# A change to a kernel

A Trainium2 kernel in Tile for eight cores. Each change is traced through the code before it is run; then its result is given, and at the end why.

## The inputs

From the reference program:

~~~python
kernel_name = 'mk_seq_preln_d1_jaxref_r8_52768e'
~~~

The reference program's inputs, by name, type and shape, before any split over the cores:

~~~text
L0_attn_x: bfloat16 [2, 1024, 128]
L0_attn_Wq: bfloat16 [128, 128]
L0_attn_bq: bfloat16 [128]
L0_attn_Wk: bfloat16 [128, 128]
L0_attn_bk: bfloat16 [128]
L0_attn_Wv: bfloat16 [128, 128]
L0_attn_bv: bfloat16 [128]
L0_attn_Wp: bfloat16 [128, 128]
L0_attn_bp: bfloat16 [128]
L0_attn_rel_bias_table: bfloat16 [32, 16]
L0_ffn_Wr: bfloat16 [128, 8]
L0_ffn_norm_w: bfloat16 [8, 128]
L0_ffn_Wg: bfloat16 [8, 128, 256]
L0_ffn_Wu: bfloat16 [8, 128, 256]
L0_ffn_Wd: bfloat16 [8, 256, 128]
L0_ffn_f_norm: bfloat16 [128]
L0_ffn_fWg: bfloat16 [128, 64]
L0_ffn_fWu: bfloat16 [128, 64]
L0_ffn_fWd: bfloat16 [64, 128]
~~~

## The kernel

This version passes the check below. Parts that the changes do not touch are left out, as marked.

~~~python
import math
import ml_dtypes
import numpy as np
import concourse.bass as bass
from concourse import mybir
from concourse.kernels.custom_comms.mesh import tile_mesh_einops_device
F32 = mybir.dt.float32
FR = mybir.dt.float32r
BF = mybir.dt.bfloat16
AF = mybir.ActivationFunctionType
OP = mybir.AluOpType
GROUPS = [list(range(8))]
SCALE = 1.0 / math.sqrt(8.0)
NEAR = 240
QK2_MAX = (66.0 / SCALE) ** 2
TABLE_MAX = 6.0 / (2 * SCALE)
def input_shard_spec():
    cols = ("core_b", "hbm")
    return {
        "L0_attn_x": ("core_a", None, None),
        "L0_attn_Wq": (None, cols),
        "L0_attn_Wk": (None, cols),
        "L0_attn_Wv": (None, cols),
        "L0_attn_bq": (cols,),
        "L0_attn_bk": (cols,),
        "L0_attn_rel_bias_table": (None, cols),
    }
def _bucket(n):
    n = np.maximum(n, 0)
    ns = np.maximum(n, 1).astype(np.float32)
    big = 16 + (np.log(ns / np.float32(16)) / np.float32(math.log(8.0)) * np.float32(16)).astype(np.int32)
    return np.where(n < 16, n, np.minimum(big, 31))
# ... lines 33 to 41 left out
    eye = np.eye(128, dtype=np.float32)
# ... lines 43 to 59 left out
def kernel(tc, ins, outs):
    with tc.manual_schedule():
        _body(tc, ins, outs)
def _body(tc, ins, outs):
# ... lines 64 to 71 left out
    scr = nc.dram_tensor("toep", [4, 128 + NEAR], BF, kind="Internal")
    scr2 = nc.dram_tensor("toep_full", [4, 2047], BF, kind="Internal")
    A = lambda n: ins["L0_attn_" + n]
    M = lambda n: ins["L0_ffn_" + n]
    x = A("x")
    out = outs[0]
    V, S, G, T = nc.vector, nc.scalar, nc.gpsimd, nc.tensor
    AX = mybir.AxisListType.X
# ... lines 80 to 87 left out
    ):
        xn_ = [wk.tile([128, 4, 128], BF, name=f"x{v}") for v in range(2)]
        xsrc = lambda v: x[0, 512 * v:512 * v + 512, :].rearrange("(j p) c -> p j c", p=128)
        ident = cp.tile([128, 128], BF, name="ident")
        w = cp.tile([128, 96], BF, name="w")
        taug = cp.tile([33, 4], BF, name="taug")
        t31 = cp.tile([1, 4], BF, name="t31")
        oh = cp.tile([33, 128 + NEAR], BF, name="oh")
        bqk = cp.tile([128, 64], BF, name="bqk")
        cs = cp.tile([128, 8, 16], F32, name="cs")
        c2 = cp.tile([128, 768], BF, name="c2")
        rev_t = cp.tile([128, 128], BF, name="rev_t")
# ... lines 100 to 109 left out
        G.dma_start(out=taug[0:32, :], in_=A("rel_bias_table")[:, :])
        nc.sync.dma_start(out=cs[:], in_=c_cs[:, :, :])
        G.dma_start(out=t31[:], in_=A("rel_bias_table")[31:32, :])
# ... lines 113 to 115 left out
        avg = cp.tile([128, 128], BF, name="avg")
        V.memset(avg[:], 1.0 / 128)
        warm = cp.tile([1, 1], F32, name="warm")
        V.memset(warm[:], 0.0)
        S.preload_act_table_set("natural_log_exp_and_others")
        S.activation(out=warm[:], in_=warm[:], func=AF.Exp)
        ones = cp.tile([1, 128], BF, name="ones")
        V.memset(ones[:], 1.0)
        mones = cp.tile([1, 128], BF, name="mones")
        V.memset(mones[:], -1.0)
        Qn = wk.tile([128, 8, 4, 32], BF, name="Qn")
        Kn = wk.tile([128, 8, 4, 32], BF, name="Kn")
        V.memset(Qn[:].rearrange("p j a c -> p (j a) c")[:, :, 24:32], 0.0)
        V.memset(Kn[:].rearrange("p j a c -> p (j a) c")[:, :, 24:32], 0.0)
        Vx = cp.tile([128, 8, 4, 36], FR, name="Vx")
        pwe3 = cp.tile([128, 3], F32, name="pwe3")
        G.memset(pwe3[:, 0:2], -0.5)
        G.memset(pwe3[:, 2:3], 0.5)
        ebase = cp.tile([128, 8], F32, name="ebase")
# ... lines 135 to 137 left out
        G.memset(bass.AP(tensor=v0.tensor, offset=v0.offset + 32, ap=[v0.ap[0], [144, 8], [37, 4]]), 1.0)
        vfr = Vx[:]
        wc = wk.tile([128, 96], F32, name="wc")
        whl = cp.tile([128, 2, 96], BF, name="whl")
        def centre():
            wm = pms.tile([128, 96], F32, name="wm", tag="ms")
            T.matmul(wm[:], lhsT=avg[:], rhs=w[:], start=True, stop=True)
            V.tensor_tensor(out=wc[:], in0=w[:], in1=wm[:], op=OP.subtract)
            V.tensor_copy(out=whl[:, 0, :], in_=wc[:])
            V.tensor_tensor(out=whl[:, 1, :], in0=wc[:], in1=whl[:, 0, :], op=OP.subtract)
        QT = cp.tile([128, 1024], BF, name="QT")
        KT = cp.tile([128, 1024], BF, name="KT")
        xT = wk.tile([128, 8, 128], BF, name="xT")
        L = [dict(), dict()]
        def ln_stats(v, js=range(4)):
            d = L[v]
            if "st" not in d:
                d["st"] = wk.tile([128, 4, 6], F32, name=f"st{v}")
            for j in js:
                V.bn_stats(out=d["st"][:, j, :], in_=xn_[v][:, j, :])
        def ln_rstd(v):
            d = L[v]
            st = d["st"]
            dm = wk.tile([128, 4], F32, name=f"dm{v}")
            sv = wk.tile([128, 4], F32, name=f"sv{v}")
            rs = wk.tile([128, 4], F32, name=f"rs{v}")
            V.tensor_tensor(out=dm[:], in0=st[:, :, 1], in1=st[:, :, 4], op=OP.subtract)
            V.tensor_tensor(out=sv[:], in0=st[:, :, 2], in1=st[:, :, 5], op=OP.add)
            V.tensor_tensor(out=dm[:], in0=dm[:], in1=dm[:], op=OP.mult)
            V.tensor_scalar(out=sv[:], in0=sv[:], scalar1=1.0 / 128, scalar2=1e-5, op0=OP.mult, op1=OP.add)
            V.scalar_tensor_tensor(out=sv[:], in0=dm[:], scalar=0.25, in1=sv[:], op0=OP.mult, op1=OP.add)
            lv = wk.tile([128, 4], F32, name=f"lv{v}")
            S.activation(out=lv[:], in_=sv[:], func=AF.Ln)
            S.activation(out=rs[:], in_=lv[:], func=AF.Exp, scale=-0.5)
            d["rs"] = rs
        def ln_xT(v, eng):
            xps = psc.tile([128, 4, 128], BF, name=f"xps{v}", tag="sc")
            for j in range(4):
                T.transpose(out=xps[:, j, :], in_=xn_[v][:, j, :], identity=ident[:])
            if eng is S:
                S.copy(out=xT[:, 4 * v:4 * v + 4, :], in_=xps[:])
            else:
                V.tensor_copy(out=xT[:, 4 * v:4 * v + 4, :], in_=xps[:])
        def ln_proj(v):
            pj = (pms if v else psc).tile([128, 4, 128], F32, name=f"pj{v}", tag="ms" if v else "sc")
            pqk = pj[:].rearrange("p j c -> p (j c)")[:, 0:256].rearrange("p (j c) -> p j c", c=64)
            pv_ = pj[:].rearrange("p j c -> p (j c)")[:, 256:384].rearrange("p (j c) -> p j c", c=32)
            for j in range(4):
                for s_ in range(2):
                    T.matmul(pqk[:, j, :], lhsT=xT[:, 4 * v + j, :], rhs=whl[:, s_, 0:64], start=s_ == 0 and j == 0, stop=False)
                    T.matmul(pv_[:, j, :], lhsT=xT[:, 4 * v + j, :], rhs=whl[:, s_, 64:96], start=False, stop=s_ == 1 and j == 3)
            L[v]["pqk"], L[v]["pv"] = pqk, pv_
        def rope_bias(v, eng, eng0=None):
            J0 = 4 * v
            csv = cs[:, J0:J0 + 4, :]
            tb = lambda lo, hi: csv[:, :, lo:hi].unsqueeze(2).to_broadcast([128, 4, 8, hi - lo])
            bc = wk.tile([128, 4, 8, 8], F32, name=f"bc{v}")
            bt = wk.tile([128, 4, 8, 8], F32, name=f"bt{v}")
            bv_ = bqk[:].rearrange("p (h d) -> p h d", d=8).unsqueeze(1)
            (eng0 or eng).tensor_tensor(out=bc[:], in0=bv_.to_broadcast([128, 4, 8, 8]), in1=tb(0, 8), op=OP.mult)
            eng.tensor_tensor(out=bt[:, :, :, 0:4], in0=bv_[:, :, :, 4:8].to_broadcast([128, 4, 8, 4]), in1=tb(8, 12), op=OP.mult)
            eng.tensor_tensor(out=bt[:, :, :, 4:8], in0=bv_[:, :, :, 0:4].to_broadcast([128, 4, 8, 4]), in1=tb(12, 16), op=OP.mult)
            eng.tensor_tensor(out=bc[:], in0=bc[:], in1=bt[:], op=OP.add)
            L[v]["bc"] = bc
        def rope(v):
            d = L[v]
            pqk, rs = d["pqk"], d["rs"]
            csr = wk.tile([128, 4, 16], F32, name=f"csr{v}")
            V.tensor_tensor(out=csr[:], in0=cs[:, 4 * v:4 * v + 4, :], in1=rs[:].unsqueeze(2).to_broadcast([128, 4, 16]), op=OP.mult)
            tb = lambda lo, hi: csr[:, :, lo:hi].unsqueeze(2).to_broadcast([128, 4, 8, hi - lo])
            q4 = pqk.rearrange("p j (h d) -> p j h d", d=8)
            m1 = wk.tile([128, 4, 8, 8], F32, name=f"m1{v}")
            m2 = wk.tile([128, 4, 8, 8], F32, name=f"m2{v}")
            V.tensor_tensor(out=m1[:], in0=q4, in1=tb(0, 8), op=OP.mult)
            V.tensor_tensor(out=m2[:, :, :, 0:4], in0=q4[:, :, :, 4:8], in1=tb(8, 12), op=OP.mult)
            V.tensor_tensor(out=m2[:, :, :, 4:8], in0=q4[:, :, :, 0:4], in1=tb(12, 16), op=OP.mult)
            V.tensor_tensor(out=m1[:], in0=m1[:], in1=m2[:], op=OP.add)
            d["m1"] = m1
        def rope_end(v):
            d = L[v]
            m1 = d["m1"]
            rp = wk.tile([128, 2, 4, 32], F32, name=f"rp{v}")
            V.tensor_tensor(
                out=rp[:].rearrange("p q j c -> p j q c"),
                in0=m1[:].rearrange("p j (q a) d -> p j q (a d)", q=2),
                in1=d["bc"][:].rearrange("p j (q a) d -> p j q (a d)", q=2), op=OP.add)
            d["rp"] = rp
        def v_evac(v):
            V.tensor_tensor(
                out=bass.AP(tensor=vfr.tensor, offset=vfr.offset + 576 * v, ap=[vfr.ap[0], [144, 4], [44, 4], [1, 8]]),
                in0=L[v]["pv"].rearrange("p j (a d) -> p j a d", d=8),
                in1=L[v]["rs"][:].unsqueeze(2).unsqueeze(3).to_broadcast([128, 4, 4, 8]), op=OP.mult)
        def hilo(v, qc, kc, mid=None):
            J0 = 4 * v
            rp = L[v]["rp"]
            q_r = rp[:, 0].rearrange("p j (a d) -> p (j a) d", d=8)
            k_r = rp[:, 1].rearrange("p j (a d) -> p (j a) d", d=8)
            qv = Qn[:, J0:J0 + 4].rearrange("p j a (s d) -> p (j a) s d", d=8)
            kv = Kn[:, J0:J0 + 4].rearrange("p j a (s d) -> p (j a) s d", d=8)
            kc(out=kv[:, :, 0:2, :], in_=k_r.unsqueeze(2).to_broadcast([128, 16, 2, 8]))
            qc(out=qv[:, :, 0:3:2, :], in_=q_r.unsqueeze(2).to_broadcast([128, 16, 2, 8]))
            v_evac(v)
            if mid:
                mid()
            V.tensor_tensor(out=qv[:, :, 1, :], in0=q_r, in1=qv[:, :, 0, :], op=OP.subtract)
            V.tensor_tensor(out=kv[:, :, 2, :], in0=k_r, in1=kv[:, :, 0, :], op=OP.subtract)
        def qkT0(mid):
            qps = psc.tile([128, 4, 128], BF, name="qps", tag="sc")
            kps = psc.tile([128, 4, 128], BF, name="kps", tag="sc")
            for j in range(4):
                T.transpose(out=qps[:, j, :], in_=Qn[:, j].rearrange("p a c -> p (a c)"), identity=ident[:])
            for j in range(4):
                T.transpose(out=kps[:, j, :], in_=Kn[:, j].rearrange("p a c -> p (a c)"), identity=ident[:])
            V.tensor_copy(out=QT[:, 0:512], in_=qps[:].rearrange("p j t -> p (j t)"))
            S.copy(out=KT[:, 0:512], in_=kps[:].rearrange("p j t -> p (j t)"))
            mid()
        qkb = []
        def qT1():
            both = pms.tile([128, 2, 4, 128], BF, name="qk_ps", tag="ms")
            qkb.append(both)
            for j in range(4):
                T.transpose(out=both[:, 0, j, :], in_=Qn[:, 4 + j].rearrange("p a c -> p (a c)"), identity=ident[:])
            V.tensor_copy(out=QT[:, 512:1024], in_=both[:, 0].rearrange("p j t -> p (j t)"))
        def kT1():
            both = qkb[0]
            for j in range(4):
                T.transpose(out=both[:, 1, j, :], in_=Kn[:, 4 + j].rearrange("p a c -> p (a c)"), identity=ident[:])
            V.tensor_copy(out=KT[:, 512:1024], in_=both[:, 1].rearrange("p j t -> p (j t)"))
        hank = wk.tile([128, 4, NEAR], BF, name="hank")
        EB = cp.tile([128, 4, NEAR], F32, name="EB")
        fsbt = []
        def toeplitz():
            fps = ppv.tile([4, 128 + NEAR], F32, name="fps", tag="pv")
            T.matmul(fps[:], lhsT=taug[:], rhs=oh[:], start=True, stop=True)
            fsb = wk.tile([4, 128 + NEAR], BF, name="fsb")
            fsbt.append(fsb)
            S.copy(out=fsb[:], in_=fps[:])
            nc.sync.dma_start(out=scr[:, :], in_=fsb[:])
            sa = scr[:, :]
            nc.sync.dma_start(out=hank[:], in_=bass.AP(tensor=sa.tensor, offset=0, ap=[[1, 128], [128 + NEAR, 4], [1, NEAR]]))
        epst = [None, None]
        def near_factor(h, step):
            if step == 0:
                eps_ = ppv.tile([128, 2, NEAR], F32, name=f"eps{h}", tag="pv")
                epst[h] = eps_
                T.matmul(eps_[:], lhsT=rev, rhs=hank[:, 2 * h:2 * h + 2, :], start=True, stop=False)
                T.matmul(eps_[:], lhsT=mones[:], rhs=t31[:, 2 * h:2 * h + 2].unsqueeze(2).to_broadcast([1, 2, NEAR]), start=False, stop=True)
            else:
                S.activation(out=EB[:, 2 * h:2 * h + 2, :], in_=epst[h][:], func=AF.Exp, scale=SCALE)
        def spin(n):
            d = psc.tile([128, 2, 512], F32, name=f"spin{len(spins)}", tag="sc")
            spins.append(d)
            for _ in range(n):
                T.matmul(d[:, 0, 0:128], lhsT=ident[:], rhs=ident[:], start=True, stop=True)
        spins = []
        ln_stats(0)
        ln_rstd(0)
        ln_xT(0, S)
        toeplitz()
        spin(4)
        centre()
        spin(6)
        rope_bias(0, G, V)
        ln_stats(1, [0])
        ln_proj(0)
        ln_xT(1, S)
        spin(4)
        ln_proj(1)
        rope(0)
        rope_end(0)
        spin(14)
        hilo(0, S.copy, G.tensor_copy, mid=lambda: ln_stats(1, [1]))
        ln_stats(1, [2, 3])
        rope_bias(1, G)
        qkT0(lambda: ln_rstd(1))
        pid = nc.sync.partition_id()
        eye = cp.tile([128, 128], F32, name="eye")
        wp = cp.tile([128, 128], BF, name="wp")
        bvb = cp.tile([128, 1], BF, name="bvb")
        bpr = cp.tile([1, 128], BF, name="bpr")
        xs = wk.tile([128, 8, 32], BF, name="xs")
        nc.sync.dma_start(out=c2[:], in_=c_2[:, 128:896])
        nc.sync.dma_start(out=xs[:], in_=x[0, :, :].rearrange("(i p) c -> p i c", p=128)[:, :, bass.ds((pid % 4) * 32, 32)])
        nc.sync.dma_start(out=eye[:], in_=c_eye[:, :])
        nc.sync.dma_start(out=wp[:], in_=A("Wp")[:, :])
        nc.sync.dma_start(out=bvb[:], in_=A("bv")[:].unsqueeze(1))
        nc.sync.dma_start(out=bpr[:], in_=A("bp")[:].unsqueeze(0))
        wr_b = cp.tile([128, 8], BF, name="wr_b")
        nc.sync.dma_start(out=wr_b[:], in_=M("Wr")[:, :])
        nwt = cp.tile([128, 9], BF, name="nwt")
        nc.sync.dma_start(out=nwt[:, 0:8], in_=M("norm_w")[:, :].rearrange("e c -> c e"))
        nc.sync.dma_start(out=nwt[:, 8:9], in_=M("f_norm")[:].unsqueeze(1))
        wgu_r = wk.tile([128, 8, 2, 256], BF, name="wgu_r")
        fgu_r = wk.tile([128, 2, 64], BF, name="fgu_r")
        wd = cp.tile([128, 8, 2, 128], BF, name="wd")
        fwd = cp.tile([64, 128], BF, name="fwd")
# ... lines 334 to 339 left out
        smask = cp.tile([128, 8], F32, name="smask")
        nc.sync.dma_start(out=smask[:], in_=c_sm[bass.ds(pid, 1), :].to_broadcast([128, 8]))
        wgu = cp.tile([128, 8, 2, 256], BF, name="wgu")
        fgu = cp.tile([128, 2, 64], BF, name="fgu")
        nwf = cp.tile([128, 9], F32, name="nwf")
        wr = cp.tile([128, 8], F32, name="wr")
        xrc = wk.tile([128, 2, 128], F32, name="xrc")
        xrx = wk.tile([128, 8, 32], BF, name="xrx")
        ohb = wk.tile([128, 2, 8], BF, name="ohb")
        bvm = wk.tile([128, 128], BF, name="bvm")
        def x_exchange():
            tile_mesh_einops_device(tc, xrx[:], xs[:], rearrange="R (t S) i c -> S (i t) R c", replica_groups=GROUPS)
        def small_consts():
            G.tensor_copy(out=bvm[:], in_=bvb[:].to_broadcast([128, 128]))
            G.tensor_copy(out=wr[:], in_=wr_b[:])
            G.tensor_copy(out=nwf[:], in_=nwt[:])
        def scale_w(e):
            V.tensor_scalar(out=wgu[:, e], in0=wgu_r[:, e], scalar1=nwf[:, e:e + 1], scalar2=None, op0=OP.mult)
            if e == 7:
                V.tensor_scalar(out=fgu[:], in0=fgu_r[:], scalar1=nwf[:, 8:9], scalar2=None, op0=OP.mult)
        def residual():
            rr = pms.tile([128, 2, 128], F32, name="rr", tag="ms")
            for v in range(2):
                T.matmul(rr[:, v, :], lhsT=bvm[:], rhs=wp[:], start=True, stop=False)
                T.matmul(rr[:, v, :], lhsT=ones[:], rhs=bpr[:], start=False, stop=False)
                for b in range(2):
                    T.matmul(rr[:, v, :], lhsT=sel(v, b), rhs=xrx[:, 4 * b:4 * b + 4, :].rearrange("p r c -> p (r c)"), start=False, stop=b == 1)
            V.tensor_copy(out=xrc[:], in_=rr[:])
# ... lines 368 to 384 left out
        def scores(m):
            if m >= len(pairs):
                return
            d = pairs[m]
            for pr in range(2):
                d["s"][pr] = psc.tile([128, 2, 512], F32, name=f"s{d['nm']}_{pr}", tag="sc")
            nI = len(d["items"])
            for k, (J, qs, wdt, off) in enumerate(d["items"]):
                for a in range(4):
                    T.matmul(d["s"][a // 2][:, a % 2, off:off + wdt], lhsT=KT[32 * a:32 * a + 32, 128 * J:128 * J + 128],
                             rhs=QT[32 * a:32 * a + 32, qs:qs + wdt], start=k == 0, stop=k == nI - 1, tile_position=(32 * a, 0))
        def expo(m, pr):
            d = pairs[m]
            P = pp.tile([128, 2, 512], FR, name=f"P{d['nm']}_{pr}", tag="P")
            d["P"][pr] = P
            S.activation(out=P[:, :, 0:d["tot"]], in_=d["s"][pr][:, :, 0:d["tot"]], func=AF.Exp, scale=SCALE)
        def near(m, pr, eng):
            d = pairs[m]
            for (J, qs, wdt, off) in d["items"]:
                u0 = qs - 128 * J
                nw = min(NEAR - u0, wdt)
                if nw > 0:
                    sl = d["P"][pr][:, :, off:off + nw]
                    eng.tensor_tensor(out=sl, in0=sl.bitcast(F32), in1=EB[:, 2 * pr:2 * pr + 2, u0:u0 + nw], op=OP.mult)
        def pvmm(m, prs=(0, 1)):
            if m < 0:
                return
            d = pairs[m]
            if d["first"] and 0 in prs:
                pvt[d["v"]] = ppv.tile([36, 512], F32, name=f"pv{d['v']}", tag="pv")
            pv = pvt[d["v"]]
            c0 = d["c0"]
            for pr in prs:
                for k, (J, qs, wdt, off) in enumerate(d["items"]):
                    for i in range(2):
                        T.matmul(pv[:, qs - c0:qs - c0 + wdt], lhsT=Vx[:, J, 2 * pr + i, :], rhs=d["P"][pr][:, i, off:off + wdt],
                                 start=d["first"] and pr == 0 and i == 0 and k == 0, stop=d["last"] and pr == 1 and i == 1 and k == len(d["items"]) - 1)
        yrt = [None, None]
        ysbt = [None, None]
        def y_evac(v):
            pv = pvt[v]
            ysb = wk.tile([36, 512], F32, name=f"ysb{v}")
            ysbt[v] = ysb
            V.tensor_copy(out=ysb[:, 0:256], in_=pv[:, 0:256])
            if v:
                S.copy(out=ysb[:, 256:512], in_=pv[:, 256:512])
            else:
                V.tensor_copy(out=ysb[:, 256:512], in_=pv[:, 256:512])
        def y_out(v):
            ysb = ysbt[v]
            yt = pms.tile([128, 4, 36], F32, name=f"yt{v}", tag="ms")
            for i in range(4):
                T.transpose(out=yt[:, i, :], in_=ysb[:, 128 * i:128 * i + 128], identity=eye[0:36, 0:36])
            rec = wk.tile([128, 4, 4], F32, name=f"rec{v}")
            V.reciprocal(out=rec[:], in_=yt[:, :, 32:36])
            yn = wk.tile([128, 4, 32], F32, name=f"yn{v}")
            V.tensor_tensor(
                out=yn[:].rearrange("p i (a d) -> p i a d", d=8), in0=yt[:, :, 0:32].rearrange("p i (a d) -> p i a d", d=8),
                in1=rec[:].unsqueeze(3).to_broadcast([128, 4, 4, 8]), op=OP.mult)
            V.copy_predicated(out=yn[:].rearrange("p i c -> p (i c)"), mask=bad[:].to_broadcast([128, 128]),
                              data=yfb[:, 4 * v:4 * v + 4, :].rearrange("p i c -> p (i c)"))
            yr = wk.tile([64, 8, 32], F32, name=f"yr{v}")
            tile_mesh_einops_device(tc, yr[:], yn[:], rearrange="R (t S) i c -> S (i t) R c", replica_groups=GROUPS)
            yrt[v] = yr
        mx = wk.tile([128, 2, 2], F32, name="mx")
        m3 = wk.tile([128, 3], F32, name="m3")
        G.memset(m3[:], 0.0)
        bad = wk.tile([128, 1], mybir.dt.int32, name="bad")
        yfb = cp.tile([128, 8, 32], F32, name="yfb")
        G.memset(yfb[:], 0.0)
        def guard_sq(v):
            sq = wk.tile([128, 256], F32, name=f"sq{v}")
            rpf = L[v]["rp"][:].rearrange("p q j c -> p (q j c)")
            G.tensor_tensor(out=sq[:], in0=rpf, in1=rpf, op=OP.mult)
            L[v]["sq"] = sq
        def guard_max(v):
            n2 = wk.tile([128, 32], F32, name=f"n2{v}")
            V.reduce_sum(out=n2[:], in_=L[v]["sq"][:].rearrange("p (n d) -> p n d", d=8), axis=AX)
            V.reduce_max(out=mx[:, v, :], in_=n2[:].rearrange("p (q n) -> p q n", q=2), axis=AX)
        def guard_all():
            V.tensor_tensor(out=m3[:, 0:2], in0=mx[:, 0, :], in1=mx[:, 1, :], op=OP.max)
            V.tensor_reduce(out=m3[0:32, 2:3], in_=taug[0:32, :], axis=AX, op=OP.max, apply_absolute_value=True)
            mt = pms.tile([3, 128], F32, name="mt", tag="ms")
            T.transpose(out=mt[:], in_=m3[:], identity=eye[:])
            m1_ = wk.tile([3, 1], F32, name="m1_")
            V.reduce_max(out=m1_[:], in_=mt[:], axis=AX)
            L[0]["m1_"] = m1_
        def guard_flag():
            mb = pms.tile([128, 3], F32, name="mb", tag="ms")
            T.matmul(mb[:], lhsT=L[0]["m1_"][:].to_broadcast([3, 128]), rhs=eye[0:3, 0:3], start=True, stop=True)
            fl = wk.tile([128, 4], F32, name="fl")
            V.tensor_copy(out=fl[:, 0:3], in_=mb[:])
            V.tensor_scalar(out=fl[:, 3:4], in0=fl[:, 0:1], scalar1=fl[:, 1:2], scalar2=QK2_MAX, op0=OP.mult, op1=OP.is_le)
            V.tensor_scalar(out=fl[:, 2:3], in0=fl[:, 2:3], scalar1=TABLE_MAX, scalar2=fl[:, 3:4], op0=OP.is_le, op1=OP.mult)
            V.tensor_scalar(out=bad[:], in0=fl[:, 2:3], scalar1=0.5, scalar2=None, op0=OP.is_lt)
        def exact_attention():
            fS = psc.tile([128, 2, 512], F32, name="fS", tag="sc")
            fM = pms.tile([128, 4, 128], F32, name="fM", tag="ms")
            flag = nc.values_load(bad[0:1, 0:1], skip_runtime_bounds_check_because="only compared with 1")
            with tc.If(flag == 1):
                n0 = 1023 - 127
                frow = wk.tile([4, 2047], BF, name="frow")
                G.memset(frow[:, 0:n0], -1e30)
                V.tensor_copy(out=frow[:, n0:n0 + 128 + NEAR], in_=fsbt[0][:])
                V.tensor_copy(out=frow[:, n0 + 128 + NEAR:], in_=fsbt[0][:, 127 + NEAR:128 + NEAR].to_broadcast([4, 2047 - n0 - 128 - NEAR]))
                nc.sync.dma_start(out=scr2[:, :], in_=frow[:])
                BH = wk.tile([128, 4, 1920], BF, name="BH")
                sa = scr2[:, :]
                nc.sync.dma_start(out=BH[:], in_=bass.AP(tensor=sa.tensor, offset=0, ap=[[1, 128], [2047, 4], [1, 1920]]))
                m = wk.tile([128, 2], F32, name="fm")
                P = wk.tile([128, 1024], F32, name="fP")
                PT = wk.tile([128, 4, 128], FR, name="fPT")
                QB = wk.tile([128, 128], BF, name="QB")
                hm = wk.tile([128, 4], F32, name="hm")
                G.memset(hm[:], 0.0)
                for a in range(4):
                    G.memset(hm[32 * a:32 * a + 32, a:a + 1], 1.0)
                Sf = fS[:].rearrange("p b c -> p (b c)")
                with tc.For_i(0, 8) as I:
                    for a in range(4):
                        V.tensor_scalar(out=QB[:], in0=QT[:, bass.ds(I * 128, 128)], scalar1=hm[:, a:a + 1], scalar2=None, op0=OP.mult)
                        for c in (0, 512):
                            r0, r1 = 1023 - c, 511 - c
                            T.matmul(Sf[:, c:c + 512], lhsT=QB[:], rhs=KT[:, r0:r1 if r1 >= 0 else None:-1], start=True, stop=False)
                            T.matmul(Sf[:, c:c + 512], lhsT=ident[:], rhs=BH[:, a, bass.ds(I * 128 + c, 512)], start=False, stop=True)
                        V.reduce_max(out=m[:, 0:1], in_=Sf, axis=AX)
                        V.tensor_scalar(out=m[:, 1:2], in0=m[:, 0:1], scalar1=-SCALE, scalar2=None, op0=OP.mult)
                        S.activation(out=P[:], in_=Sf[:, ::-1], func=AF.Exp, scale=SCALE, bias=m[:, 1:2])
                        for g in (0, 4):
                            for j in range(g, g + 4):
                                T.transpose(out=fM[:, j - g, :], in_=P[:, 128 * j:128 * j + 128], identity=eye[:])
                            V.tensor_copy(out=PT[:], in_=fM[:])
                            for j in range(g, g + 4):
                                T.matmul(fS[:, 0, 0:36], lhsT=PT[:, j - g, :], rhs=Vx[:, j, a, :], start=j == 0, stop=j == 7)
                        V.reciprocal(out=m[:, 0:1], in_=fS[:, 0, 32 + a:33 + a])
                        V.tensor_scalar(out=yfb[:].rearrange("p i c -> p (i c)")[:, bass.ds(I * 32 + 8 * a, 8)],
                                        in0=fS[:, 0, 8 * a:8 * a + 8], scalar1=m[:, 0:1], scalar2=None, op0=OP.mult)
        R = [dict(), dict()]
        def route_units(v):
            d = R[v]
            def u0():
                yr = yrt[v]
                yp = pms.tile([128, 2, 64], F32, name=f"yp{v}", tag="ms")
                for b in range(2):
                    T.transpose(out=yp[:, b, :], in_=yr[:, 4 * b:4 * b + 4, :].rearrange("p r c -> p (r c)"), identity=eye[0:64, 0:64])
                d["yp"] = yp
            def u1():
                yh = wk.tile([128, 128], BF, name=f"yh{v}")
                yl = wk.tile([128, 128], BF, name=f"yl{v}")
                ypf = d["yp"][:].rearrange("p b t -> p (b t)")
                if v:
                    S.copy(out=yh[:], in_=ypf)
                else:
                    V.tensor_copy(out=yh[:], in_=ypf)
                V.tensor_tensor(out=yl[:], in0=ypf, in1=yh[:], op=OP.subtract)
                d["yh"], d["yl"] = yh, yl
            def u2():
                z = pms.tile([128, 128], F32, name=f"z{v}", tag="ms")
                T.matmul(z[:], lhsT=d["yh"][:], rhs=wp[:], start=True, stop=False)
                T.matmul(z[:], lhsT=d["yl"][:], rhs=wp[:], start=False, stop=True)
                d["z"] = z
            def u3():
                act = v == 0
                x2 = wk.tile([128, 128], F32, name=f"x2_{v}")
                V.tensor_tensor(out=x2[:], in0=d["z"][:], in1=xrc[:, v, :], op=OP.add)
                st = wk.tile([128, 6], F32, name=f"st2_{v}")
                mv = wk.tile([128, 2], F32, name=f"mv{v}")
                V.bn_stats(out=st[:], in_=x2[:])
                V.bn_aggr(out=mv[:], in_=st[:])
                va = wk.tile([128, 3], F32, name=f"va{v}")
                V.tensor_scalar(out=va[:, 0:3:2], in0=mv[:, 1:2].to_broadcast([128, 2]), scalar1=1.0 + 1e-6, scalar2=1e-11, op0=OP.mult, op1=OP.add)
                pw = wk.tile([128, 3], F32, name=f"pw{v}")
                if not act:
                    G.tensor_tensor(out=pw[:, 0:1], in0=va[:, 0:1], in1=pwe3[:, 0:1], op=OP.pow)
                V.tensor_scalar(out=va[:, 1:2], in0=mv[:, 1:2], scalar1=1e-5, scalar2=None, op0=OP.add)
                if not act:
                    G.tensor_tensor(out=pw[:, 1:3], in0=va[:, 1:3], in1=pwe3[:, 1:3], op=OP.pow)
                d["va"] = va
                d.update(x2=x2, mv=mv, pw=pw)
            def u3b():
                va, pw = d["va"], d["pw"]
                lv2 = wk.tile([128, 2], F32, name=f"lv2{v}")
                S.activation(out=lv2[:], in_=va[:, 0:2], func=AF.Ln)
                S.activation(out=pw[:, 0:2], in_=lv2[:], func=AF.Exp, scale=-0.5)
                S.activation(out=pw[:, 2:3], in_=lv2[:, 0:1], func=AF.Exp, scale=0.5)
            def u4():
                h = wk.tile([128, 128], F32, name=f"h{v}")
                V.tensor_scalar(out=h[:], in0=d["x2"][:], scalar1=d["mv"][:, 0:1], scalar2=d["pw"][:, 0:1], op0=OP.subtract, op1=OP.mult)
                hp = pms.tile([128, 128], F32, name=f"hp{v}", tag="ms")
                T.transpose(out=hp[:], in_=h[:], identity=eye[:])
                d["hp"] = hp
            def u5():
                hTf = wk.tile([128, 128], F32, name=f"hTf{v}")
                hTb = wk.tile([128, 128], BF, name=f"hTb{v}")
                V.tensor_copy(out=hTb[:], in_=d["hp"][:])
                if v:
                    S.copy(out=hTf[:], in_=d["hp"][:])
                else:
                    V.tensor_copy(out=hTf[:], in_=d["hp"][:])
                d["hTb"], d["hTf"] = hTb, hTf
            def u6():
                lp = pms.tile([128, 8], F32, name=f"lp{v}", tag="ms")
                T.matmul(lp[:], lhsT=d["hTf"][:], rhs=wr[:], start=True, stop=True)
                d["lp"] = lp
            def u7():
                pw = d["pw"]
                lg = wk.tile([128, 8], F32, name=f"lg{v}")
                V.tensor_scalar(out=lg[:], in0=d["lp"][:], scalar1=pw[:, 1:2], scalar2=pw[:, 2:3], op0=OP.mult, op1=OP.mult)
                m8 = wk.tile([128, 8], F32, name=f"m8{v}")
                V.max(out=m8[:], in_=lg[:])
                lm = wk.tile([128, 8], F32, name=f"lm{v}")
                V.tensor_scalar(out=lm[:], in0=lg[:], scalar1=m8[:, 0:1], scalar2=None, op0=OP.subtract)
                ex = wk.tile([128, 8], F32, name=f"ex{v}")
# ... lines 598 to 600 left out
                ohf = wk.tile([128, 8], F32, name=f"ohf{v}")
# ... lines 602 to 604 left out
            def u7b():
                S.activation(out=d["ex"][:], in_=d["lm"][:], func=AF.Exp)
            def u8():
                xn = wk.tile([128, 128], F32, name=f"xn{v}")
                G.tensor_scalar(out=xn[:], in0=d["x2"][:], scalar1=d["mv"][:, 0:1], scalar2=d["pw"][:, 1:2], op0=OP.subtract, op1=OP.mult)
                base = wk.tile([128, 128], F32, name=f"base{v}")
                G.tensor_tensor(out=base[:], in0=d["x2"][:], in1=xn[:], op=OP.add)
                d.update(xn=xn, base=base)
            def u9():
                sm = wk.tile([128, 2], F32, name=f"sm{v}")
                V.reduce_sum(out=sm[:, 0:1], in_=d["ex"][:], axis=AX)
                V.reciprocal(out=sm[:, 1:2], in_=sm[:, 0:1])
                wt = wk.tile([128, 8], F32, name=f"wt{v}")
                V.scalar_tensor_tensor(out=wt[:], in0=d["ex"][:], scalar=sm[:, 1:2], in1=d["ohf"][:], op0=OP.mult, op1=OP.mult)
                sw = wk.tile([128, 1], F32, name=f"sw{v}")
                V.reduce_sum(out=sw[:], in_=wt[:], axis=AX)
                accp = wk.tile([128, 128], F32, name=f"accp{v}")
                G.tensor_scalar(out=accp[:], in0=d["xn"][:], scalar1=sw[:], scalar2=None, op0=OP.mult)
                acc = wk.tile([128, 128], F32, name=f"acc{v}")
                d.update(wt=wt, acc=acc, accp=accp)
            return [u0, u1, u2, u3, u4, u5, u6, u7, u8, u9, u3b, u7b]
        def e_up(v, g):
            d = R[v]
            if g == 4:
                gu = ppv.tile([128, 2, 256], F32, name=f"gu{v}_{g}", tag="pv")
# ... lines 630 to 633 left out
            gu = psc.tile([128, 2, 512], F32, name=f"gu{v}_{g}", tag="sc")
# ... lines 635 to 639 left out
        def e_act(v, g):
            d = R[v]
            gu = d["gu", g]
            pr, wd_ = (64, 128) if g == 4 else (128, 512)
            ga = ap_.tile([pr, wd_], BF, name=f"ga{v}_{g}", tag="ga")
            S.activation(out=ga[:], in_=gu[0:pr, 0, 0:wd_], func=AF.Gelu)
            d["ga", g] = ga
        def e_mul(v, g):
            d = R[v]
            gu = d["gu", g]
            pr, wd_ = (64, 128) if g == 4 else (128, 512)
            at = ap_.tile([pr, wd_], BF, name=f"at{v}_{g}", tag="at")
            src = gu[0:64, 0, 128:256] if g == 4 else gu[:, 1, :]
            V.tensor_tensor(out=at[:], in0=d["ga", g][:], in1=src, op=OP.mult)
            d["at", g] = at
        def e_dn(v, g):
            d = R[v]
            at = d["at", g]
            if g == 4:
                T.matmul(d["gu", 4][:, 1, 0:128], lhsT=at[:], rhs=fwd[:], start=True, stop=True)
                return
            D = d["gu", g][:, 0, 0:256].rearrange("p (i c) -> p i c", i=2)
            d["D", g] = D
            for i in range(2):
                for f in range(2):
                    T.matmul(D[:, i, :], lhsT=at[:, 256 * i + 128 * f:256 * i + 128 * f + 128], rhs=wd[:, 2 * g + i, f, :], start=f == 0, stop=f == 1)
        def e_acc(v, g):
            d = R[v]
            if g == 4:
                fo = wk.tile([128, 128], F32, name=f"fo{v}")
# ... lines 670 to 675 left out
            for i in range(2):
                e = 2 * g + i
                D = d["D", g][:, i, :]
                if i == 1 and g < 3:
                    t = ap_.tile([128, 128], F32, name=f"t{v}_{g}", tag="t")
                    S.activation(out=t[:], in_=D, func=AF.Copy, scale=wt[:, e:e + 1])
                    G.tensor_tensor(out=d["accp"][:], in0=d["accp"][:], in1=t[:], op=OP.add)
                elif e == 0:
                    V.tensor_scalar(out=acc[:], in0=D, scalar1=wt[:, e:e + 1], scalar2=None, op0=OP.mult)
                else:
                    V.scalar_tensor_tensor(out=acc[:], in0=D, scalar=wt[:, e:e + 1], in1=acc[:], op0=OP.mult, op1=OP.add)
        gat = wk.tile([128, 8, 16], BF, name="gat")
        def count_gather():
            tile_mesh_einops_device(tc, gat[:], ohb[:].rearrange("p v e -> p (v e)"), repeat="R p c -> S p R c", replica_groups=GROUPS)
        def positions():
            gs = wk.tile([128, 16], BF, name="gs")
            gl = wk.tile([128, 16], BF, name="gl")
            gmk = wk.tile([128, 8, 16], F32, name="gmk")
            with nc.allow_low_precision(reason="counts up to 8 are exact in bf16"):
                V.reduce_sum(out=gs[:], in_=gat[:].rearrange("p r c -> p c r"), axis=AX)
                G.tensor_tensor(out=gmk[:], in0=gat[:], in1=smask[:].unsqueeze(2).to_broadcast([128, 8, 16]), op=OP.mult)
                V.reduce_sum(out=gl[:], in_=gmk[:].rearrange("p r c -> p c r"), axis=AX)
            pos = pms.tile([128, 2, 8], F32, name="pos", tag="ms")
            for v in range(2):
                T.matmul(pos[:, v, :], lhsT=(lstr, a_le)[v], rhs=gs[:, 0:8], start=True, stop=False)
                T.matmul(pos[:, v, :], lhsT=(a_lt, lstr)[v], rhs=gs[:, 8:16], start=False, stop=False)
                T.matmul(pos[:, v, :], lhsT=ident[:], rhs=gl[:, 8 * v:8 * v + 8], start=False, stop=True)
            ov = wk.tile([128, 2, 2], F32, name="ov")
            dr = wk.tile([128, 2, 8], F32, name="dr")
            for v in range(2):
                V.scalar_tensor_tensor(out=dr[:, v, :], in0=pos[:, v, :], scalar=512.0, in1=R[v]["ohf"][:], op0=OP.is_ge, op1=OP.mult)
            V.reduce_max(out=ov[:, 0, :], in_=dr[:], axis=AX)
            V.tensor_scalar(out=ov[:, 1, :], in0=ov[:, 0, :], scalar1=-1.0, scalar2=1.0, op0=OP.mult, op1=OP.add)
            for v in range(2):
                R[v]["ov"], R[v]["nov"] = ov[:, 0, v:v + 1], ov[:, 1, v:v + 1]
        def fin_base(v):
            d = R[v]
            fb = wk.tile([128, 128], F32, name=f"fb{v}")
            G.tensor_scalar(out=fb[:], in0=d["fo"][:], scalar1=d["ov"], scalar2=None, op0=OP.mult)
            G.tensor_tensor(out=fb[:], in0=fb[:], in1=d["base"][:], op=OP.add)
            d["fb"] = fb
        def final(v):
            d = R[v]
            res = wk.tile([128, 128], BF, name=f"res{v}")
            V.scalar_tensor_tensor(out=res[:], in0=d["acc"][:], scalar=d["nov"], in1=d["fb"][:], op0=OP.mult, op1=OP.add)
            ev = wk.tile([128, 8, 128], BF, name=f"ev{v}")
            tile_mesh_einops_device(tc, ev[:], res[:], repeat="R p c -> S p R c", replica_groups=GROUPS)
            for b in range(2):
                nc.sync.dma_start(out=out[b, 512 * v:512 * v + 512, :].rearrange("(k r) c -> k r c", r=8), in_=ev[64 * b:64 * b + 64])
        r0, r1 = route_units(0), route_units(1)
        NP = len(pairs)
        scores(0)
        expo(0, 0)
        x_exchange()
        rope(1)
        guard_sq(0)
        rope_end(1)
        near_factor(0, 0)
        expo(0, 1)
        scores(1)
        near_factor(0, 1)
        near_factor(1, 0)
        hilo(1, V.tensor_copy, G.tensor_copy)
        expo(1, 0)
        near_factor(1, 1)
        qT1()
        kT1()
        expo(1, 1)
        scores(2)
        guard_sq(1)
        small_consts()
        near(0, 0, V)
        near(0, 1, G)
        near(1, 0, V)
        near(1, 1, G)
        guard_max(0)
        expo(2, 0)
        scores(3)
        pvmm(0)
        expo(2, 1)
        near(2, 0, V)
        near(2, 1, G)
        guard_max(1)
        expo(3, 0)
        scores(4)
        pvmm(1)
        guard_all()
        expo(3, 1)
        near(3, 0, V)
        near(3, 1, G)
        expo(4, 0)
        scores(5)
        pvmm(2)
        y_evac(0)
        guard_flag()
        expo(4, 1)
        near(4, 0, V)
        near(4, 1, G)
        expo(5, 0)
        scores(6)
        residual()
        pvmm(3)
        expo(5, 1)
        near(5, 0, V)
        near(5, 1, G)
        exact_attention()
        y_out(0)
        scale_w(0)
        expo(6, 0)
        scores(7)
        pvmm(4)
        expo(6, 1)
        near(6, 0, V)
        near(6, 1, G)
        scale_w(1)
        scale_w(2)
        expo(7, 0)
        scores(8)
        pvmm(5)
        r0[0]()
        r0[1]()
        expo(7, 1)
        scale_w(3)
        expo(8, 0)
        scores(9)
        r0[2]()
        pvmm(6)
        r0[3]()
        pvmm(7)
        scale_w(4)
        expo(8, 1)
        r0[10]()
        r0[4]()
        r0[5]()
        scale_w(5)
        expo(9, 0)
        pvmm(8)
        expo(9, 1)
        scale_w(6)
        scale_w(7)
        pvmm(NP - 1)
        y_evac(1)
        r0[6]()
        r0[7]()
        r0[11]()
        y_out(1)
        e_up(0, 0)
        wrm2 = cp.tile([1, 1], F32, name="wrm2")
        S.activation(out=wrm2[:], in_=warm[:], func=AF.Gelu)
        e_up(0, 1)
        e_act(0, 0)
        e_act(0, 1)
        r0[8]()
        e_mul(0, 0)
        e_up(0, 4)
        e_act(0, 4)
        e_dn(0, 0)
        r0[9]()
        e_mul(0, 1)
        r1[0]()
        r1[1]()
        r1[2]()
        e_up(0, 2)
        e_act(0, 2)
        e_acc(0, 0)
        r1[3]()
        e_dn(0, 1)
        e_mul(0, 4)
        e_dn(0, 4)
        r1[4]()
        r1[5]()
        e_up(1, 0)
        r1[6]()
        e_act(1, 0)
        e_acc(0, 1)
        e_mul(0, 2)
        r1[7]()
        count_gather()
        e_acc(0, 4)
# ... lines 855 to 892 left out
~~~

## The check

Each version is built for the chip and then run in the instruction-level simulator with its race detector on. The run must end, and the outputs must be finite and agree with the reference within bounds. A version can fail by a data race, a semaphore race, a deadlock, NaN or inf, wrong values, a read of memory that it has not written, or a refusal by the build. The simulator fills memory that was never written with NaN and refuses most reads of bytes that still belong to an earlier tile. Tile gives a tile its slot at its first write; tiles of one tag take their slots in the order in which the code first writes them, while other ready work may be reordered; a deadlock over slots is found when the kernel is built.

## Change 1, to the kernel above

~~~diff
--- before.py
+++ after.py
@@ -186,7 +186,7 @@
                 for s_ in range(2):
                     T.matmul(pqk[:, j, :], lhsT=xT[:, 4 * v + j, :], rhs=whl[:, s_, 0:64], start=s_ == 0 and j == 0, stop=False)
                     T.matmul(pv_[:, j, :], lhsT=xT[:, 4 * v + j, :], rhs=whl[:, s_, 64:96], start=False, stop=s_ == 1 and j == 3)
-            L[v]["pqk"], L[v]["pv"] = pqk, pv_
+            L[v]["pqk"], L[v]["pv"], L[v]["pj"] = pqk, pv_, pj
         def rope_bias(v, eng, eng0=None):
             J0 = 4 * v
             csv = cs[:, J0:J0 + 4, :]
@@ -289,6 +289,9 @@
             spins.append(d)
             for _ in range(n):
                 T.matmul(d[:, 0, 0:128], lhsT=ident[:], rhs=ident[:], start=True, stop=True)
+        def spin_pj(n):
+            for _ in range(n):
+                T.matmul(L[1]["pj"][:, 3, :], lhsT=ident[:], rhs=ident[:], start=True, stop=True)
         spins = []
         ln_stats(0)
         ln_rstd(0)
@@ -305,7 +308,7 @@
         ln_proj(1)
         rope(0)
         rope_end(0)
-        spin(14)
+        spin(10)
         hilo(0, S.copy, G.tensor_copy, mid=lambda: ln_stats(1, [1]))
         ln_stats(1, [2, 3])
         rope_bias(1, G)
@@ -441,17 +444,18 @@
             V.tensor_tensor(
                 out=yn[:].rearrange("p i (a d) -> p i a d", d=8), in0=yt[:, :, 0:32].rearrange("p i (a d) -> p i a d", d=8),
                 in1=rec[:].unsqueeze(3).to_broadcast([128, 4, 4, 8]), op=OP.mult)
-            V.copy_predicated(out=yn[:].rearrange("p i c -> p (i c)"), mask=bad[:].to_broadcast([128, 128]),
-                              data=yfb[:, 4 * v:4 * v + 4, :].rearrange("p i c -> p (i c)"))
+            V.copy_predicated(out=yfb[v].rearrange("p i c -> p (i c)"), mask=ok[:].to_broadcast([128, 128]), data=yn[:].rearrange("p i c -> p (i c)"))
+            yn = yfb[v]
             yr = wk.tile([64, 8, 32], F32, name=f"yr{v}")
-            tile_mesh_einops_device(tc, yr[:], yn[:], rearrange="R (t S) i c -> S (i t) R c", replica_groups=GROUPS)
+            tile_mesh_einops_device(tc, yr[:], yn, rearrange="R (t S) i c -> S (i t) R c", replica_groups=GROUPS)
             yrt[v] = yr
         mx = wk.tile([128, 2, 2], F32, name="mx")
         m3 = wk.tile([128, 3], F32, name="m3")
         G.memset(m3[:], 0.0)
-        bad = wk.tile([128, 1], mybir.dt.int32, name="bad")
-        yfb = cp.tile([128, 8, 32], F32, name="yfb")
-        G.memset(yfb[:], 0.0)
+        ok = wk.tile([128, 1], mybir.dt.int32, name="ok")
+        yfb_all = cp.tile([128, 8, 32], F32, name="yfb")
+        yfb = [yfb_all[:, 4 * v:4 * v + 4, :] for v in range(2)]
+        G.memset(yfb_all[:], 0.0)
         def guard_sq(v):
             sq = wk.tile([128, 256], F32, name=f"sq{v}")
             rpf = L[v]["rp"][:].rearrange("p q j c -> p (q j c)")
@@ -461,27 +465,32 @@
             n2 = wk.tile([128, 32], F32, name=f"n2{v}")
             V.reduce_sum(out=n2[:], in_=L[v]["sq"][:].rearrange("p (n d) -> p n d", d=8), axis=AX)
             V.reduce_max(out=mx[:, v, :], in_=n2[:].rearrange("p (q n) -> p q n", q=2), axis=AX)
-        def guard_all():
-            V.tensor_tensor(out=m3[:, 0:2], in0=mx[:, 0, :], in1=mx[:, 1, :], op=OP.max)
-            V.tensor_reduce(out=m3[0:32, 2:3], in_=taug[0:32, :], axis=AX, op=OP.max, apply_absolute_value=True)
+        def guard_all(step):
+            if step == 0:
+                V.tensor_tensor(out=m3[:, 0:2], in0=mx[:, 0, :], in1=mx[:, 1, :], op=OP.max)
+                V.tensor_reduce(out=m3[0:32, 2:3], in_=taug[0:32, :], axis=AX, op=OP.max, apply_absolute_value=True)
+                return
             mt = pms.tile([3, 128], F32, name="mt", tag="ms")
             T.transpose(out=mt[:], in_=m3[:], identity=eye[:])
             m1_ = wk.tile([3, 1], F32, name="m1_")
             V.reduce_max(out=m1_[:], in_=mt[:], axis=AX)
             L[0]["m1_"] = m1_
-        def guard_flag():
-            mb = pms.tile([128, 3], F32, name="mb", tag="ms")
-            T.matmul(mb[:], lhsT=L[0]["m1_"][:].to_broadcast([3, 128]), rhs=eye[0:3, 0:3], start=True, stop=True)
+        def guard_flag(step):
+            if step == 0:
+                mb = pms.tile([128, 3], F32, name="mb", tag="ms")
+                T.matmul(mb[:], lhsT=L[0]["m1_"][:].to_broadcast([3, 128]), rhs=eye[0:3, 0:3], start=True, stop=True)
+                L[0]["mb"] = mb
+                return
+            mb = L[0]["mb"]
             fl = wk.tile([128, 4], F32, name="fl")
             V.tensor_copy(out=fl[:, 0:3], in_=mb[:])
             V.tensor_scalar(out=fl[:, 3:4], in0=fl[:, 0:1], scalar1=fl[:, 1:2], scalar2=QK2_MAX, op0=OP.mult, op1=OP.is_le)
-            V.tensor_scalar(out=fl[:, 2:3], in0=fl[:, 2:3], scalar1=TABLE_MAX, scalar2=fl[:, 3:4], op0=OP.is_le, op1=OP.mult)
-            V.tensor_scalar(out=bad[:], in0=fl[:, 2:3], scalar1=0.5, scalar2=None, op0=OP.is_lt)
+            V.tensor_scalar(out=ok[:], in0=fl[:, 2:3], scalar1=TABLE_MAX, scalar2=fl[:, 3:4], op0=OP.is_le, op1=OP.mult)
         def exact_attention():
-            fS = psc.tile([128, 2, 512], F32, name="fS", tag="sc")
-            fM = pms.tile([128, 4, 128], F32, name="fM", tag="ms")
-            flag = nc.values_load(bad[0:1, 0:1], skip_runtime_bounds_check_because="only compared with 1")
-            with tc.If(flag == 1):
+            fA = pms.tile([128, 512], F32, name="fA", tag="ms")
+            fB = ppv.tile([128, 512], F32, name="fB", tag="pv")
+            flag = nc.values_load(ok[0:1, 0:1], skip_runtime_bounds_check_because="only compared with 0")
+            with tc.If(flag == 0):
                 n0 = 1023 - 127
                 frow = wk.tile([4, 2047], BF, name="frow")
                 G.memset(frow[:, 0:n0], -1e30)
@@ -499,26 +508,27 @@
                 G.memset(hm[:], 0.0)
                 for a in range(4):
                     G.memset(hm[32 * a:32 * a + 32, a:a + 1], 1.0)
-                Sf = fS[:].rearrange("p b c -> p (b c)")
                 with tc.For_i(0, 8) as I:
                     for a in range(4):
                         V.tensor_scalar(out=QB[:], in0=QT[:, bass.ds(I * 128, 128)], scalar1=hm[:, a:a + 1], scalar2=None, op0=OP.mult)
                         for c in (0, 512):
                             r0, r1 = 1023 - c, 511 - c
-                            T.matmul(Sf[:, c:c + 512], lhsT=QB[:], rhs=KT[:, r0:r1 if r1 >= 0 else None:-1], start=True, stop=False)
-                            T.matmul(Sf[:, c:c + 512], lhsT=ident[:], rhs=BH[:, a, bass.ds(I * 128 + c, 512)], start=False, stop=True)
-                        V.reduce_max(out=m[:, 0:1], in_=Sf, axis=AX)
-                        V.tensor_scalar(out=m[:, 1:2], in0=m[:, 0:1], scalar1=-SCALE, scalar2=None, op0=OP.mult)
-                        S.activation(out=P[:], in_=Sf[:, ::-1], func=AF.Exp, scale=SCALE, bias=m[:, 1:2])
+                            T.matmul((fB if c else fA)[:], lhsT=QB[:], rhs=KT[:, r0:r1 if r1 >= 0 else None:-1], start=True, stop=False)
+                            T.matmul((fB if c else fA)[:], lhsT=ident[:], rhs=BH[:, a, bass.ds(I * 128 + c, 512)], start=False, stop=True)
+                        V.reduce_max(out=m[:, 0:1], in_=fA[:], axis=AX)
+                        V.reduce_max(out=m[:, 1:2], in_=fB[:], axis=AX)
+                        V.tensor_scalar(out=m[:, 1:2], in0=m[:, 0:1], scalar1=m[:, 1:2], scalar2=-SCALE, op0=OP.max, op1=OP.mult)
+                        S.activation(out=P[:, 512:1024], in_=fA[:, ::-1], func=AF.Exp, scale=SCALE, bias=m[:, 1:2])
+                        S.activation(out=P[:, 0:512], in_=fB[:, ::-1], func=AF.Exp, scale=SCALE, bias=m[:, 1:2])
                         for g in (0, 4):
                             for j in range(g, g + 4):
-                                T.transpose(out=fM[:, j - g, :], in_=P[:, 128 * j:128 * j + 128], identity=eye[:])
-                            V.tensor_copy(out=PT[:], in_=fM[:])
+                                T.transpose(out=fA[:, 128 * (j - g):128 * (j - g) + 128], in_=P[:, 128 * j:128 * j + 128], identity=eye[:])
+                            V.tensor_copy(out=PT[:].rearrange("p j q -> p (j q)"), in_=fA[:])
                             for j in range(g, g + 4):
-                                T.matmul(fS[:, 0, 0:36], lhsT=PT[:, j - g, :], rhs=Vx[:, j, a, :], start=j == 0, stop=j == 7)
-                        V.reciprocal(out=m[:, 0:1], in_=fS[:, 0, 32 + a:33 + a])
-                        V.tensor_scalar(out=yfb[:].rearrange("p i c -> p (i c)")[:, bass.ds(I * 32 + 8 * a, 8)],
-                                        in0=fS[:, 0, 8 * a:8 * a + 8], scalar1=m[:, 0:1], scalar2=None, op0=OP.mult)
+                                T.matmul(fB[:, 0:36], lhsT=PT[:, j - g, :], rhs=Vx[:, j, a, :], start=j == 0, stop=j == 7)
+                        V.reciprocal(out=m[:, 0:1], in_=fB[:, 32 + a:33 + a])
+                        V.tensor_scalar(out=yfb_all[:].rearrange("p i c -> p (i c)")[:, bass.ds(I * 32 + 8 * a, 8)],
+                                        in0=fB[:, 8 * a:8 * a + 8], scalar1=m[:, 0:1], scalar2=None, op0=OP.mult)
         R = [dict(), dict()]
         def route_units(v):
             d = R[v]
@@ -724,6 +734,7 @@
                 nc.sync.dma_start(out=out[b, 512 * v:512 * v + 512, :].rearrange("(k r) c -> k r c", r=8), in_=ev[64 * b:64 * b + 64])
         r0, r1 = route_units(0), route_units(1)
         NP = len(pairs)
+        spin(8)
         scores(0)
         expo(0, 0)
         x_exchange()
@@ -733,33 +744,37 @@
         near_factor(0, 0)
         expo(0, 1)
         scores(1)
+        spin_pj(12)
         near_factor(0, 1)
         near_factor(1, 0)
         hilo(1, V.tensor_copy, G.tensor_copy)
         expo(1, 0)
         near_factor(1, 1)
+        scores(2)
         qT1()
+        guard_sq(1)
+        guard_max(0)
         kT1()
         expo(1, 1)
-        scores(2)
-        guard_sq(1)
+        guard_max(1)
         small_consts()
         near(0, 0, V)
         near(0, 1, G)
+        guard_all(0)
         near(1, 0, V)
         near(1, 1, G)
-        guard_max(0)
         expo(2, 0)
         scores(3)
+        guard_all(1)
         pvmm(0)
+        guard_flag(0)
         expo(2, 1)
         near(2, 0, V)
         near(2, 1, G)
-        guard_max(1)
+        guard_flag(1)
         expo(3, 0)
         scores(4)
         pvmm(1)
-        guard_all()
         expo(3, 1)
         near(3, 0, V)
         near(3, 1, G)
@@ -767,49 +782,48 @@
         scores(5)
         pvmm(2)
         y_evac(0)
-        guard_flag()
+        exact_attention()
         expo(4, 1)
         near(4, 0, V)
         near(4, 1, G)
         expo(5, 0)
         scores(6)
-        residual()
+        y_out(0)
         pvmm(3)
         expo(5, 1)
         near(5, 0, V)
         near(5, 1, G)
-        exact_attention()
-        y_out(0)
         scale_w(0)
         expo(6, 0)
         scores(7)
+        residual()
         pvmm(4)
         expo(6, 1)
         near(6, 0, V)
         near(6, 1, G)
         scale_w(1)
-        scale_w(2)
         expo(7, 0)
         scores(8)
+        r0[0]()
         pvmm(5)
-        r0[0]()
         r0[1]()
+        scale_w(2)
         expo(7, 1)
+        pvmm(6)
         scale_w(3)
         expo(8, 0)
         scores(9)
         r0[2]()
-        pvmm(6)
         r0[3]()
         pvmm(7)
-        scale_w(4)
         expo(8, 1)
         r0[10]()
         r0[4]()
         r0[5]()
+        scale_w(4)
+        pvmm(8)
+        expo(9, 0)
         scale_w(5)
-        expo(9, 0)
-        pvmm(8)
         expo(9, 1)
         scale_w(6)
         scale_w(7)
~~~

### Trace

1. Hunks in order.
- `ln_proj` also stores the tile `pj` under `L[v]["pj"]`.
- `spin_pj(n)` is new: matmuls into `L[1]["pj"][:, 3, :]`, fp32 columns 384..511 of a tag `ms` bank.
- `spin(14)` becomes `spin(10)`, and `spin(8)` is added before `scores(0)` (tag `sc`).
- `y_out`: the predicated copy is inverted. `yn` goes into slice `yfb[v]` under mask `ok`, and the slice feeds the exchange.
- `bad` becomes `ok` (int32); `yfb_all` is split into two views.
- `guard_all` and `guard_flag` are split in two steps (`mt`, `mb`, tag `ms`).
- `exact_attention`: `fS` (`sc`) and `fM` (`ms`) are replaced by `fA` (`ms`) and `fB` (`pv`); its loop body is rewritten.
- The call order moves: `scores(2)`, the guards, `exact_attention`, `y_out(0)`, `residual`, `r0[0]`, `pvmm(6)`, `pvmm(8)`, `scale_w`.

2. Does `spin_pj` damage the projections? `pqk` holds columns 0..255 and `pv_` 256..383. Index 3 is 384..511, inside the 2 KiB bank and disjoint. `start=True` clears the bank's written bits, but the Trainium skill's PSUM page says bits only, not data. No later matmul accumulates into `pqk` or `pv_`, since `ln_proj(1)` ended with `stop=s_ == 1 and j == 3`. `v_evac(1)` in `hilo(1)` still finds its sums.

3. Can PE and VectorE meet in that bank? `rope(1)` reads `pqk` before `spin_pj(12)`, and `v_evac(1)` reads after it. Tile serialises two engines on one bank of one tensor, so the PE waits for `rope(1)` and the VectorE waits for the spin. `rope(1)` itself needs only `rs` from ScalarE, the loaded `cs` and earlier PE work. There is no cycle. The next `ms` tile, `qk_ps`, is first written in `qT1`, after `v_evac(1)`.

4. How many slots have the PSUM tags? The pool lines are left out, so the old code is used. There `scores(6)` wrote `s6_0` and `s6_1`, unread until `expo(6, ·)` after the `If`, while `fS` was needed inside it. Each of these `sc` tiles is 2 x 512 x 4 = 4096 bytes, two banks. If the block is not interleaved with outside code, three live tiles mean three slots, six banks. That leaves two banks, one each for `ms` and `pv`. This tightest layout is used below.

5. `scores(2)` now precedes `qT1`, `kT1` and `expo(1, 1)`. Does it read unwritten `QT`? `y_evac(0)` follows `pvmm(2)`, so pairs 0..2 carry all of v=0: widths 512+384+256+128 = 1280 columns, three tiles of 512. Causal keys are J 0..3 and queries 0..511, which `qkT0` filled. Pair construction is left out, but this follows from the evacuation place. Slots: `s1_1` is live, `s2_0` takes the one free after pair 0, and `s2_1` takes `s1_0`'s, released by the earlier `expo(1, 0)`. With two slots it would wait for `expo(1, 1)` on ScalarE, which needs only `scores(1)`. Either way it closes.

6. `spin(8)`: its tile comes after `qps` and `kps`, is never read, and releases when its matmuls end. `spins` gives it a fresh name. `s0_0` and `s0_1` follow in order.

7. Guards. `guard_max(0)` reads `sq` from `guard_sq(0)`, far earlier. `guard_max(1)` follows `guard_sq(1)`, whose `rp` came from `rope_end(1)`. `guard_all(0)` then reads both rows of `mx`. `mt` is written after `kT1`'s copy frees `qk_ps`; `mb` waits for `m1_`. PE order is `scores(3)`, `mt`, `pvmm(0)`, `mb`; VectorE order is `near(1,0)`, the reduce, `near(2,0)`, `fl`. Does the reduce need anything behind `mb`? No, only `mt`. Closed.

8. Is `ok` right? `(fl2 <= TABLE_MAX) * fl3`, with `fl3` in {0, 1}, gives 1 or 0, written to int32. A NaN compares false and gives 0. `flag == 0` is the old bad case. `fl[:, 0:3]` is copied from `mb` first, and `fl[:, 3:4]` is made before its use as a scalar.

9. `exact_attention` moves to just after `y_evac(0)` and before `expo(4, 1)`. Does any engine inside need something issued only after it? `scores(5)` is ahead of it on the PE: live are `s4_1`, `s5_0`, `s5_1`, three tiles, with `s4_0` freed by `expo(4, 0)`. So the PE reaches the `If` without `expo(4, 1)`. `fA` takes the `ms` slot after `mb`, read in `guard_flag(1)`. `fB` takes the `pv` slot after `pv0`, whose two readers are the copies of `y_evac(0)`. `pv1` is first written at `pvmm(3)`, behind the block. Tag order holds.

10. Loop arithmetic. Old `P = exp(Sf[:, ::-1])`: `P[0:512]` is the reverse of the c=512 half, now `fB`; `P[512:1024]` is the reverse of `fA`. That matches. The maximum is `max(m0, m1) * -SCALE`, equal to the old bias. Transposes overwrite `fA` after both exponentials: g=0 uses j 0..3 at offsets 0,128,256,384; g=4 repeats them after the copy to `PT`. The sums use `fB[:, 0:36]`, start at j=0 and stop at j=7, while transposes go to another bank, so the bits of `fB` survive. The iterations I=0, 3 and 7 write `yfb_all` from columns 0, 96 and 224; with a=3 the last is 248..255, inside 256.

11. `y_out`: who writes `yfb` first? `G.memset(yfb_all[:], 0.0)`, then possibly the block, then the predicated copy. With ok=1 every element of `yfb[v]` becomes `yn`; with ok=0 the exact values stay. The slice `4v..4v+3` is contiguous, 128 fp32 per partition, so `rearrange` is a plain view. The exchange receives the same shape [128, 4, 32], now with offset 128v. The internals of the exchange are not printed; a sliced source is the least proven operand here. Views 0 and 1 are disjoint, so `y_out(1)` does not disturb the first send.

12. Later `ms` order: `fA`, `yt0`, `rr`, `yp0`, `z0`. `yt0` ends with the VectorE multiply; `rr` with the copy to `xrc`, before `u3` reads it; `yp0` with `u1`, before `z0`. `r0[0]` ahead of `pvmm(5)` makes the PE wait for the exchange of `y_out(0)`, whose VectorE work precedes and needs no `pvmm(5)`. Could that starve `P`? `expo(7, 0)` needs five tiles of `P` with pairs 5 and 6 live, as `expo(2, 0)` already needs before `pvmm(0)`. A closed count.

13. `pvmm(6)` follows `expo(6, 1)` and both `near(6, ·)`; `pvmm(8)` follows `expo(8, 1)`. The move of `pvmm(6)` releases `P` sooner. `scores(9)` needs the slot of `s8_0`, released by `expo(8, 0)` in front of it. `scale_w(2)`, `(4)`, `(5)` still precede `e_up` in program order.

14. Weighing. No ordering, value or slot fault follows from the printed lines. The riskiest new access is `fB` in the single `pv` slot inside the `If`, closed by `y_evac(0)` before it and `pvmm(3)` after it. Remaining doubt sits in the sliced exchange source and the unseen pool sizes. The forecast is that the version passes.

Verdict before the run: it passes the check (chance of passing: 83 in 100).

### Result

The version passed the check.

## Why change 1 passed

A near version deadlocked:

~~~text
concourse.bass_interp.DeadlockException: Deadlock detected!
Tile fS_551 (needed by I-560, BassTileConditionalBlock from kernel.py::493) is waiting for a slot of tag 'sc' of pool 'psc' (bufs=3); all of that tag's slots are held by s1_5_1_515, s1_6_0_530, s1_6_1_531.
If the tiles on a line above must be live at the same time, raise bufs= for their tag or give some of them another tag.
Core 0, ins I-703, InstActivation from kernel.py::403 deadlocked waiting for instruction I-560, BassTileConditionalBlock from kernel.py::493 to start in instruction I-703
[cut]
~~~

From that version to this one (the hunks that bear on the fault; one other is left out):

~~~diff
--- before.py
+++ after.py
@@ -488,6 +488,6 @@
             V.tensor_scalar(out=ok[:], in0=fl[:, 2:3], scalar1=TABLE_MAX, scalar2=fl[:, 3:4], op0=OP.is_le, op1=OP.mult)
         def exact_attention():
-            fS = psc.tile([128, 2, 512], F32, name="fS", tag="sc")
-            fM = pms.tile([128, 4, 128], F32, name="fM", tag="ms")
+            fA = pms.tile([128, 512], F32, name="fA", tag="ms")
+            fB = ppv.tile([128, 512], F32, name="fB", tag="pv")
             flag = nc.values_load(ok[0:1, 0:1], skip_runtime_bounds_check_because="only compared with 0")
             with tc.If(flag == 0):
@@ -515,18 +514,20 @@
                         for c in (0, 512):
                             r0, r1 = 1023 - c, 511 - c
-                            T.matmul(Sf[:, c:c + 512], lhsT=QB[:], rhs=KT[:, r0:r1 if r1 >= 0 else None:-1], start=True, stop=False)
-                            T.matmul(Sf[:, c:c + 512], lhsT=ident[:], rhs=BH[:, a, bass.ds(I * 128 + c, 512)], start=False, stop=True)
-                        V.reduce_max(out=m[:, 0:1], in_=Sf, axis=AX)
-                        V.tensor_scalar(out=m[:, 1:2], in0=m[:, 0:1], scalar1=-SCALE, scalar2=None, op0=OP.mult)
-                        S.activation(out=P[:], in_=Sf[:, ::-1], func=AF.Exp, scale=SCALE, bias=m[:, 1:2])
+                            T.matmul((fB if c else fA)[:], lhsT=QB[:], rhs=KT[:, r0:r1 if r1 >= 0 else None:-1], start=True, stop=False)
+                            T.matmul((fB if c else fA)[:], lhsT=ident[:], rhs=BH[:, a, bass.ds(I * 128 + c, 512)], start=False, stop=True)
+                        V.reduce_max(out=m[:, 0:1], in_=fA[:], axis=AX)
+                        V.reduce_max(out=m[:, 1:2], in_=fB[:], axis=AX)
+                        V.tensor_scalar(out=m[:, 1:2], in0=m[:, 0:1], scalar1=m[:, 1:2], scalar2=-SCALE, op0=OP.max, op1=OP.mult)
+                        S.activation(out=P[:, 512:1024], in_=fA[:, ::-1], func=AF.Exp, scale=SCALE, bias=m[:, 1:2])
+                        S.activation(out=P[:, 0:512], in_=fB[:, ::-1], func=AF.Exp, scale=SCALE, bias=m[:, 1:2])
                         for g in (0, 4):
                             for j in range(g, g + 4):
-                                T.transpose(out=fM[:, j - g, :], in_=P[:, 128 * j:128 * j + 128], identity=eye[:])
-                            V.tensor_copy(out=PT[:], in_=fM[:])
+                                T.transpose(out=fA[:, 128 * (j - g):128 * (j - g) + 128], in_=P[:, 128 * j:128 * j + 128], identity=eye[:])
+                            V.tensor_copy(out=PT[:].rearrange("p j q -> p (j q)"), in_=fA[:])
                             for j in range(g, g + 4):
-                                T.matmul(fS[:, 0, 0:36], lhsT=PT[:, j - g, :], rhs=Vx[:, j, a, :], start=j == 0, stop=j == 7)
-                        V.reciprocal(out=m[:, 0:1], in_=fS[:, 0, 32 + a:33 + a])
+                                T.matmul(fB[:, 0:36], lhsT=PT[:, j - g, :], rhs=Vx[:, j, a, :], start=j == 0, stop=j == 7)
+                        V.reciprocal(out=m[:, 0:1], in_=fB[:, 32 + a:33 + a])
                         V.tensor_scalar(out=yfb_all[:].rearrange("p i c -> p (i c)")[:, bass.ds(I * 32 + 8 * a, 8)],
-                                        in0=fS[:, 0, 8 * a:8 * a + 8], scalar1=m[:, 0:1], scalar2=None, op0=OP.mult)
+                                        in0=fB[:, 8 * a:8 * a + 8], scalar1=m[:, 0:1], scalar2=None, op0=OP.mult)
         R = [dict(), dict()]
         def route_units(v):
~~~

The easiest place to break is the new position of `exact_attention()`: after `scores(5)` and before `expo(4, 1)`. There `expo(4, 0)` has freed one score tile, but three still wait for their exponentials: the second of pair 4 and both of pair 5. They fill tag `sc`, whose size the near version's message prints as `bufs=3`.

The near version still wrote `fS = psc.tile([128, 2, 512], F32, name="fS", tag="sc")`, a fourth tile. Its message lists the holders `s1_5_1_515`, `s1_6_0_530`, `s1_6_1_531`, and an InstActivation, I-703, waiting for block I-560 to start. That activation is likely `expo(4, 1)`, the first reader due to free a holder. It is issued behind the block that needs the slot, so the wait is a cycle. The deciding rule, from the message and the code order: a block's slots must come free through work issued before it.

The version that passes uses `fA` under `ms` and `fB` under `pv`. The earlier `ms` tile `mb` is read in `guard_flag(1)`, and `pv0` by both copies of `y_evac(0)`, all ahead of the block; `pv1` is first written later, in `pvmm(3)`.

The original kernel kept `fS` safe by calling the block after `expo(5, 1)`, when only the two tiles of `scores(6)` were live.

On a chip. No chip run of this version is shown, and a pass in the simulator leaves that open.

The trace in hindsight. The forecast was right. Step 9 decided it: it counted "three tiles" live and showed that `fA` and `fB` take slots freed by `guard_flag(1)` and `y_evac(0)`, without `expo(4, 1)`. 

Step 4 inferred the pool sizes from left-out lines. The message confirms its three `sc` slots; one slot each for `ms` and `pv` is still not printed. Step 5 inferred the pair construction. The pass settles, for the simulator, the sliced exchange source that step 11 left open. Whether the run took the branch `flag == 0` is not shown.

To carry over. When a conditional block is moved earlier among pipelined score tiles, count the live tiles of each tag it allocates from at its new place, and check that every slot it needs is released by work issued before the block.
